# A change to a kernel

A Trainium2 kernel in raw Bass. Each change is traced through the code before it is run; then its result is given, and at the end why.

## The inputs

The reference program's inputs, by name, type and shape:

~~~text
x: float32 [12500, 128]
src: int32 [200000]
dst: int32 [200000]
edge_attr_64: float32 [200000, 64]
edge_type_50: int32 [200000]
edge_type_9: int32 [200000]
L0_gnn_W_msg: float32 [128, 128]
L0_gnn_b_msg: float32 [128]
L0_gnn_edge_embed: float32 [9, 128]
L0_gnn_W_ih: float32 [384, 128]
L0_gnn_W_hh: float32 [384, 128]
L0_gnn_b_ih: float32 [384]
L0_gnn_b_hh: float32 [384]
L1_gnn_W: float32 [128, 128]
L1_gnn_b: float32 [128]
L1_gnn_gamma: float32 [128]
L1_gnn_beta: float32 [128]
L2_gnn_bases: float32 [4, 128, 128]
L2_gnn_comps: float32 [50, 4]
L2_gnn_alpha: float32 [50, 1]
L3_gnn_W_proj_w: float32 [128, 192]
L3_gnn_W_proj_b: float32 [128]
L3_gnn_attn_vec: float32 [4, 32]
L3_gnn_W_out_w: float32 [128, 128]
L3_gnn_W_out_b: float32 [128]
L3_gnn_ln_gamma: float32 [128]
L3_gnn_ln_beta: float32 [128]
~~~

## The kernel

This version passes the check below. Parts that the changes do not touch are left out, as marked.

~~~python
from contextlib import ExitStack
import concourse.bass as bass
from concourse import mybir
P = 128
F = 128
J = 4
GE = P * J
W = 64
U = 4
GB = 8
R = 8
LAG = 2
DEN = 32
# ... lines 14 to 16 left out
B = 2 * SC
Q = 4
WR = F + 4
UNIT = 2 * P
BLOCK = 2 * UNIT
BQ = 6
T9 = 9
T50 = 50
HEADS = 4
# ... lines 26 to 38 left out
ds = bass.ds
# ... lines 40 to 50 left out
        self.NT = -(-n_nodes // P)
# ... lines 52 to 73 left out
def bcast(ap, axis, n):
    ap = ap.unsqueeze(axis)
    shape = list(ap.shape)
    shape[axis] = n
    return ap.broadcast_to(shape)
# ... lines 79 to 86 left out
def setup_phase(nc, S, a, t):
    NB, NGP, NT, N, TR = S.NB, S.NGP, S.NT, S.N, S.NR // P
# ... lines 89 to 94 left out
    with ExitStack() as c:
        sb = lambda n, s, d=F32: c.enter_context(nc.sbuf_tensor(f"setup_{n}", s, d))
# ... lines 97 to 115 left out
        below, cols, type9_cols, part_i = flat(raw["dst"], F32), flat(low, F32), flat(raw["t50"], F32), flat(raw["prev"], I32)
# ... lines 117 to 151 left out
        for j in range(J):
            own = slice(DEN * j, DEN * j + T9)
# ... lines 154 to 156 left out
        def _(sp):
# ... lines 158 to 179 left out
            for q in range(CHUNKS):
                sp.wait_ge(normed, max(0, min(ends[q + 1], NT)))
# ... lines 182 to 198 left out
        def _(act):
# ... lines 200 to 204 left out
            act.wait_ge(n0_step, 1 + NT + 7)
            act.activation(var[:, :], var[:, :], ACT.Sqrt).then_inc(n0_step, 1)
            act.wait_ge(n0_step, 1 + NT + 10)
# ... lines 208 to 232 left out
        def _(v):
# ... lines 234 to 268 left out
            v.wait_ge(n0_step, 1 + NT)
            norm_constants(norm_link, v, stats, mean, var, tmp)
            link(v.tensor_tensor(breaks[:, :, :], prev_f[:, :, :], dst_f[:, :, :], ALU.not_equal))
            v.wait_ge(n0_step, 1 + NT + 8)
# ... lines 273 to 388 left out
def wide_turns(eng, S, t, turn, after):
    turns = S.NGP // U
# ... lines 391 to 400 left out
def pipelined(eng, S, t, stages, in_order=None, after=None):
    turns = S.NGP // U
# ... lines 403 to 430 left out
def with_nodes(eng, S, t, stages, nodes, in_order=None, after=None, at_cut=None):
# ... lines 432 to 441 left out
        for at, node in nodes:
# ... lines 443 to 486 left out
def wide_only(eng, S, t, before, in_order, after=None):
    turns = S.NGP // U
# ... lines 489 to 500 left out
def narrow_only(eng, S, t, before, stages, nodes=(), after=None):
    turns, per_body = -(-S.NGP // B), B // GB
# ... lines 503 to 513 left out
        for at, node in nodes:
# ... lines 515 to 520 left out
    with eng.Else():
# ... lines 522 to 524 left out
        for i in range(min(lead, turns - last)):
            for s in range(B):
                step(i, s)
        if turns - last > lead:
            with eng.Fori(lead, turns - last) as i:
                for s in range(B):
                    step(i, s)
        for i in range(turns - last, ends):
            for s in range(B):
                step(i, s)
        if after is not None:
            after()
def window_start(eng, S, t, g, w):
    if w is None:
        return eng.value_load(t["base"][0:1, ds(g, 1)], min_val=0, max_val=S.N - 1)
    return w * W
def one_hot(v, t, out, g, w, op=ALU.is_equal, columns=None):
    rel = bcast(t["dst_rel"][:, ds(g * J, J)], 2, W)
    window = bcast(t["iota"][:, 0:W] if columns is None else columns[:, 0:W], 1, J)
# ... lines 544 to 546 left out
def bin_hot(v, t, out, g, w, columns):
    own, columns = bcast(t["hi"][:, ds(g * J, J)], 2, columns.shape[1]), bcast(columns, 1, J)
    if w is None:
        return v.tensor_tensor(out, own, columns, ALU.is_equal)
    return v.scalar_tensor_tensor(out, own, t["win_far"][:, ds(w, 1)], columns, ALU.add, ALU.is_equal)
def tiles_of(table, at, n):
    return table.rearrange("(n p) f -> p n f", p=P)[:, ds(at, n), :]
def sum_gru_phase(nc, S, t):
    NGP, NR, PAIRS = S.NGP, S.NR, S.PAIRS
    both = t["big"]
    HI = S.NT
    with ExitStack() as c:
        sb = lambda n, s, d=F32: c.enter_context(nc.sbuf_tensor(f"L0_{n}", s, d))
        sem = lambda n: c.enter_context(nc.semaphore(f"L0_{n}"))
        ps = lambda n, s=[P, 512]: c.enter_context(nc.psum_tensor(f"L0_{n}", s, F32))
# ... lines 562 to 567 left out
        lo_hot, hi_hot = sb("lo_hot", [P, U, J, P], BF16), sb("hi_hot", [P, U, J, HI], BF16)
        none, one_b = sb("none", [P, P], BF16), sb("one_b", [P, 1], BF16)
        PER = S.TABLE // P // NGP
        zeros = sb("zeros", [P, max(F, PER * WR)])
        ps_sum, ps_hist = [ps(f"sum{k}") for k in range(2)], ps("hist")
        idx_ready, multiplied, made, added = sem("idx_ready"), sem("multiplied"), sem("made"), sem("added")
        gathered = [sem(f"gathered{k}") for k in range(R)]
        start, cleared, prep, counts, x_copied = sem("start"), sem("cleared"), sem("prep"), sem("counts"), sem("x_copied")
# ... lines 576 to 584 left out
        ps_msg, ps_h, ps_g, ps_columns = ps("ps_msg"), ps("ps_h"), ps("ps_g", [P, 2, 512]), ps("ps_columns")
# ... lines 586 to 592 left out
        def _(sp):
            sp.dma_start(type9[:, :], t["T9"]).then_inc(prep, 16)
# ... lines 595 to 602 left out
            table = t["sorted"].rearrange("(p n) f -> p (n f)", p=P)
            rest = range(NGP * PER, S.TABLE // P, PER)
            for at in rest:
                many = min(PER, S.TABLE // P - at) * WR
                sp.dma_start(table[:, at * WR:at * WR + many], zeros[:, 0:many]).then_inc(cleared, 16)
            none = zeros[:, 0:F].rearrange("p (n f) -> p n f", f=F)
            for q in range(PADS):
                sp.dma_start(tiles_of(t["H1"], 2 * PAIRS + q, 1), none).then_inc(h_out, 16)
                sp.dma_start(tiles_of(t["X1"], 2 * PAIRS + q, 1), none).then_inc(x_out, 16)
            sp.wait_ge(x_copied, 16 * (1 + (full_n < S.N) + (S.N < 2 * PAIRS * P)))
            def clear(i, r, w, s):
# ... lines 614 to 616 left out
                sp.nop(nofuse=True)
                sp.dma_start(table[:, ds((i * GB + s) * (PER * WR), PER * WR)], zeros[:, 0:PER * WR]).then_inc(cleared, 16)
            def load_turning(m, groups):
                sp.wait_ge(turned, m + 1)
                sp.dma_start(h_a[:, :, :], tiles_of(t["H0"], m * 2, 2)).then_inc(h_in, 16)
            def load_mixing(m, groups):
                sp.wait_ge(dv, m * C + C)
                sp.nop(nofuse=True)
                sp.dma_start(h_b[:, :, :], tiles_of(t["H0"], m * 2, 2)).then_inc(b_in, 16)
                sp.dma_start(x_b[:, :, :], tiles_of(t["X0"], m * 2, 2)).then_inc(b_in, 16)
            def store_x(m, groups):
                sp.wait_ge(dv, m * C + C + 10)
                sp.nop(nofuse=True)
                sp.dma_start(tiles_of(t["X1"], m * 2, 2), x1[:, :, :]).then_inc(x_out, 16)
            def store_h(m, groups):
                sp.wait_ge(acted, m * CA + CA)
                sp.nop(nofuse=True)
                sp.dma_start(tiles_of(t["H1"], m * 2, 2), h1[:, :, :]).then_inc(h_out, 16)
            with_nodes(sp, S, t, [(0, clear)], [(0, load_turning), (4, load_mixing), (12, store_x), (14, store_h)],
                       after=lambda turns: sp.wait_ge(cleared, (turns * GB + len(rest)) * 16))
# ... lines 637 to 639 left out
        def _(pool):
            def gather(i, r, w, s):
# ... lines 642 to 644 left out
                for j in range(J):
                    pool.wait_ge(idx_ready, r * GB + s + 1)
                    pool.nop(nofuse=True)
# ... lines 648 to 686 left out
        def _(v):
            v.memset(both[:, :, :], 0.0).then_inc(added, 1)
            for k in range(2):
                v.memset(ps_sum[k][:, :], 0.0).then_inc(counts, 1)
            v.memset(none[:, :], 0.0).then_inc(counts, 1)
            v.memset(one_b[:, :], 1.0).then_inc(counts, 1)
            v.tensor_copy(ps_columns[:, 0:P], t["iota"][:, :]).then_inc(start, 1)
# ... lines 694 to 697 left out
            v.wait_ge(prep, 16)
            v.wait_ge(start, 3)
            def make_hots(i, r, w, s):
                n, g, k = r * GB + s, i * GB + s, s % U
                v.wait_ge(multiplied, n + 1 + R - U)
                one_hot(v, t, onehot[:, k, :, :], g, w, columns=ps_columns)
                v.tensor_tensor(kind[:, k, :, :], bcast(type9[:, ds(g * J, J)], 2, T9),
                                bcast(ps_columns[:, 0:T9], 1, J), ALU.is_equal)
                v.tensor_tensor(lo_hot[:, k, :, :], bcast(t["lo"][:, ds(g * J, J)], 2, P),
                                bcast(ps_columns[:, 0:P], 1, J), ALU.is_equal)
                bin_hot(v, t, hi_hot[:, k, :, :], g, w, ps_columns[:, 0:HI]).then_inc(made, 1)
            def add(i, r, w, s):
# ... lines 710 to 713 left out
                v.tensor_tensor(both[:, :, ds(at, W)], both[:, :, ds(at, W)],
                                ps_sum[s % 2][:, 0:2 * W].rearrange("p (a n) -> p a n", a=2), ALU.add).then_inc(added, 1)
            def add_bias(m, groups):
                link = Link(v, dv, m * C + C)
                v.wait_ge(gated, m + 2)
                link(v.tensor_tensor(gates[:, :, :], ps_g[:, :, :], bcast(t["gate_b"][:, :], 1, 2), ALU.add))
# ... lines 720 to 753 left out
        def _(pe):
# ... lines 755 to 760 left out
            def multiply(i, r, w, s):
# ... lines 762 to 765 left out
                for j in range(J):
                    pe.matmul(ps_sum[s % 2][:, 0:W], rows[:, q, j, :], onehot[:, k, j, :], start=(j == 0), stop=(j == J - 1))
                for j in range(J):
                    pe.matmul(ps_sum[s % 2][DEN * j:DEN * j + T9, W:2 * W], kind[:, k, j, :], halves[:, k, j, :, 1], start=True, stop=True)
                for j in range(J):
                    mm = pe.matmul(ps_hist[:, 0:HI], lo_hot[:, k, j, :], hi_hot[:, k, j, :],
# ... lines 772 to 807 left out
def normed_sum(v, link, res, i, mean, var, gamma, beta, x_old):
    for k in range(Q):
        at = i * Q + k
# ... lines 811 to 813 left out
    link(v.tensor_tensor(four, four, bcast(gamma[:, :], 1, Q), ALU.mult))
    link(v.tensor_tensor(four, four, bcast(beta[:, :], 1, Q), ALU.add))
    link(v.tensor_tensor(four, four, x_old, ALU.add))
def sum_gcn_phase(nc, S, t):
    NGP, NT, NR, PAIRS = S.NGP, S.NT, S.NR, S.PAIRS
    acc = t["big"]
    with ExitStack() as c:
        sb = lambda n, s, d=F32: c.enter_context(nc.sbuf_tensor(f"L1_{n}", s, d))
        sem = lambda n: c.enter_context(nc.semaphore(f"L1_{n}"))
        ps = lambda n: c.enter_context(nc.psum_tensor(f"L1_{n}", [P, 512], F32))
# ... lines 824 to 826 left out
        HI, NU = S.NT, max(S.SETS) * BQ * 2
        before, past, every = sb("before", [P, P], BF16), sb("past", [P, P], BF16), sb("every", [P, P], BF16)
# ... lines 829 to 836 left out
        ps_sum = [ps(f"sum{k}") for k in range(2)]
        ps_seen, ps_coef, ps_columns = ps("ps_seen"), ps("ps_coef"), ps("ps_columns")
# ... lines 839 to 841 left out
        consts, prep, hot, coeffed, copied, dv = (sem(n) for n in ("consts", "prep", "hot", "coeffed", "copied", "dv"))
# ... lines 843 to 847 left out
        stats, mean, var, tmp, deg = sb("stats", [P, 2, 6]), sb("mean", [P, 2]), sb("var", [P, 2]), sb("tmp", [P, 2]), sb("deg", [P, NT])
# ... lines 849 to 854 left out
        def _(sp):
            sp.wait_ge(degrees, 2)
            for q in range(PADS):
                sp.dma_start(tiles_of(t["HB"], 2 * PAIRS + q, 1), zeros[:, :, :]).then_inc(hb_out, 16)
                sp.dma_start(tiles_of(t["X2"], 2 * PAIRS + q, 1), zeros[:, :, 0:F]).then_inc(x_out, 16)
            def load_ids(i, r, w, s):
                if s % IB == 0:
                    k = s // IB
                    sp.wait_ge(hot, r * GB + s + 1)
                    sp.nop(nofuse=True)
                    sp.dma_start(types[:, k, :, :], bcast(t["rows"][ds(i * GB + s, IB), IDS - 1, :], 0, T50)).then_inc(ids_in[k], 16)
            with_nodes(sp, S, t, [(0, load_ids)], [])
        @block.gpsimd
        def _(pool):
# ... lines 869 to 879 left out
            def gather(i, r, w, s):
                k = s % R
                for j in range(J):
                    pool.wait_ge(idx_ready, r * GB + s + 1)
                    pool.nop(nofuse=True)
# ... lines 885 to 889 left out
        def _(act):
# ... lines 891 to 929 left out
            def load_nodes(m, groups):
                act.wait_ge(node_dv, m * C + 20)
                act.dma_start(h_n[:, :, :], tiles_of(t["H1"], m * 2, 2)).then_inc(h_in, 16)
                act.dma_start(x_n[:, :, :], tiles_of(t["X1"], m * 2, 2)).then_inc(h_in, 16)
            def store_x(m, groups):
                act.wait_ge(node_dv, m * C + C + 18)
                act.dma_start(tiles_of(t["X2"], m * 2, 2), x2[:, :, :]).then_inc(x_out, 16)
            def store_products(m, groups):
                act.wait_ge(finished, m * CF + 2 * CF)
                act.dma_start(tiles_of(t["HB"], m * 2, 2), prod[:, :, :]).then_inc(hb_out, 16)
            def after(turns):
                for k in range(2):
                    act.wait_ge(coef_out[k], turns * 16 + 16)
                act.wait_ge(x_out, (PAIRS + PADS) * 16)
                act.wait_ge(hb_out, (PAIRS + PADS) * 16)
            with_nodes(act, S, t, [(R, give_indices), (0, store_coefficients)],
                       [(-1, load_nodes), (4, root_first), (7, root_second), (7, store_x), (9, normed), (11, copy_turned), (13, copy_first),
                        (15, copy_second), (15, store_products)], after=after)
        @block.vector
        def _(v):
# ... lines 950 to 952 left out
            v.memset(acc, 0.0).then_inc(added, 1)
            prepare = Link(v, prep)
# ... lines 955 to 972 left out
            for q in range(2):
                at = lambda part: bcast(id17[:, IDS + part * BASES + 2 * q:IDS + part * BASES + 2 * q + 2], 1, W)
# ... lines 975 to 980 left out
            v.scalar_tensor_tensor(t["dinv_src"][:, 0:NT], t["deg_src"][:, :], 0.5, deg[:, :], ALU.is_gt, ALU.mult).then_inc(degrees, 1)
            v.wait_ge(degrees, 6)
            v.tensor_copy(ps_columns[:, 0:P], t["iota"][:, :]).then_inc(consts, 1)
            v.wait_ge(planned, 2)
            link(v.tensor_copy(ends[0:HI, :], ps_b[0:HI, 0:2]))
            for k in range(2):
                own = slice(S.FIRST_UNIT[k], S.FIRST_UNIT[k] + NU)
# ... lines 988 to 991 left out
                link(v.tensor_copy(t["unit_col"][0:1, own], col_of[:, k, :]))
# ... lines 993 to 996 left out
            def make_hots(i, r, w, s):
                n, g = r * GB + s, i * GB + s
                v.wait_ge(multiplied, n + 1 + R - U)
                one_hot(v, t, onehot[:, s % U, :, :], g, w, columns=ps_columns).then_inc(made, 1)
            def find_bins(i, r, w, s):
# ... lines 1002 to 1004 left out
                bin_hot(v, t, bins[:, s % U, :, :], g, w, ps_columns[:, 0:HI])
# ... lines 1006 to 1017 left out
            def add(i, r, w, s):
# ... lines 1019 to 1022 left out
                v.tensor_tensor(acc[:, ds(at, W)], acc[:, ds(at, W)], ps_sum[s % 2][:, 0:W], ALU.add).then_inc(added, 1)
            def add_own(m, groups):
# ... lines 1025 to 1027 left out
                link(v.tensor_tensor(aggs[:, :], ps_a[:, 0:2 * P], acc[:, ds(m * (2 * P), 2 * P)], ALU.add), False)
# ... lines 1029 to 1039 left out
            def norm(m, groups):
# ... lines 1041 to 1046 left out
                link(v.tensor_tensor(x2[:, :, :], x2[:, :, :], bcast(t["gcn_gamma"][:, :], 1, 2), ALU.mult))
                link(v.tensor_tensor(x2[:, :, :], x2[:, :, :], bcast(t["gcn_beta"][:, :], 1, 2), ALU.add))
# ... lines 1049 to 1059 left out
            with_nodes(v, S, t, [(3, make_hots), (1, find_bins), (0, find_ranks), (0, add)],
                       [(1, add_own), (3, scale), (5, norm), (6, spread_second), (8, scales)],
                       after=lambda turns: v.wait_ge(ranked, turns * GB))
# ... lines 1063 to 1065 left out
            link(v.scalar_tensor_tensor(place_off[:, :].rearrange("p (g j) -> p g j", j=J), t["hi"][:, cut:].rearrange("p (g j) -> p g j", j=J),
                                        float(HI) - 0.5, bcast(trash[:, :], 1, NGP - S.CUT * GB), ALU.is_gt, ALU.mult))
            link(v.scalar_tensor_tensor(t["place"][:, cut:], place[:, cut:], float(S.BASE[1]), place_off[:, :], ALU.add, ALU.add))
        @block.tensor
        def _(pe):
# ... lines 1071 to 1080 left out
            def begin_chunk(k, groups):
                if groups:
                    pe.wait_ge(ranked, groups)
                pe.matmul(seen, firsts[0:HI, k, :], bcast(lower[0:HI, 0:HI], 1, J), start=True, stop=False, skip_group_check=True)
            def rank_within(i, r, w, s):
# ... lines 1086 to 1088 left out
                for j in range(J - 1):
                    mm = pe.matmul(seen[:, j + 1:J, :], every[:, :], bcast(bins[:, k, j, :], 1, J - 1 - j),
                                   start=False, stop=False, skip_group_check=True)
                mm.then_inc(within, 1)
            def rank_past(i, r, w, s):
# ... lines 1094 to 1096 left out
                for j in range(1, J):
                    pe.matmul(seen[:, 0:j, :], every[:, :], bcast(bins[:, k, j, :], 1, j),
                              start=False, stop=False, skip_group_check=True)
            def find_coefficients(i, r, w, s):
# ... lines 1101 to 1103 left out
                pe.nop(nofuse=True)
                pe.matmul(ps_coef[0:3 * BASES, :], t["relation"][0:T50, :], type_hot[:, s % 2, :], start=True, stop=True).then_inc(coeffed, 1)
            def multiply(i, r, w, s):
# ... lines 1107 to 1110 left out
                for j in range(J):
                    mm = pe.matmul(ps_sum[s % 2][:, 0:W], rows[:, k, j, :], onehot[:, s % U, j, :], start=(j == 0), stop=(j == J - 1))
# ... lines 1113 to 1137 left out
def relation_project_phase(nc, S, t):
    TURNS, WD, DEPTH, SLOTS = S.NTP // Q, F + HEADS, 3, 3
    extra = S.NR // P - S.NTP
    with ExitStack() as c:
        sb = lambda n, s, d=F32: c.enter_context(nc.sbuf_tensor(f"rel_{n}", s, d))
        sem = lambda n: c.enter_context(nc.semaphore(f"rel_{n}"))
        ps = lambda n, s: c.enter_context(nc.psum_tensor(f"rel_{n}", s, F32))
# ... lines 1145 to 1157 left out
        def _(sp):
            for i in range(TURNS):
# ... lines 1160 to 1162 left out
                sp.dma_start(x_q[:, k, :, :], tiles_of(t["X2"], i * Q, Q)).then_inc(loaded[k], 16)
        @block.vector
        def _(v):
# ... lines 1166 to 1179 left out
            def add_bias(i):
                v.wait_ge(pe_done, i * 2 + 2)
                for q in range(0, Q, 2):
                    v.tensor_tensor(prod[:, i % SLOTS, q:q + 2, :], ps_b[:, q:q + 2, 0:WD], bcast(t["proj_b"][:, :], 1, 2), ALU.add).then_inc(dv, 1)
# ... lines 1184 to 1198 left out
        def _(act):
            def store_products(i):
                act.wait_ge(dv, 1 + (i + 1) * E + C + Q // 2 if i < TURNS - 1 else 1 + TURNS * E + Q // 2)
                act.dma_start(tiles_of(t["proj"], i * Q, Q), prod[:, i % SLOTS, :, :]).then_inc(stored[i % SLOTS], 16)
            act.wait_ge(dv, 1)
            for q in range(extra):
                act.dma_start(tiles_of(t["proj"], S.NTP + q, 1), pads[:, :, :]).then_inc(stored[0], 16)
            for i in range(TURNS):
# ... lines 1207 to 1216 left out
                act.dma_start(tiles_of(t["X3"], i * Q, Q), res[:, i % SLOTS, :, :]).then_inc(stored[i % SLOTS], 16)
# ... lines 1218 to 1235 left out
def with_blocks(eng, S, t, stages, blocks, after=None):
    turns = S.NGP // U
    first = S.CUT * GB // U + 2
    assert first + S.SETS[0] < turns
    wide = eng.value_load(t["wide"][0:1, 0:1], min_val=0, max_val=1)
    def step(i, s, at=None, skip=False):
        for ahead, stage in stages:
            n = s + ahead
            if not isinstance(i, int) or 0 <= i * U + n < turns * U:
                stage(i + n // U, i + n // U, None, n % U)
        if at is not None:
            for q in range(BQ * s // U, BQ * (s + 1) // U):
                block_step(at, q, skip=skip)
    def block_step(at, q, done=False, skip=False):
        for behind, block in blocks:
            if (not done or behind > 0) and not (skip and q < behind):
                block(at + (q - behind) // BQ, (q - behind) % BQ)
    def finish(at):
        for behind, block in blocks:
            for q in range(-behind, 0):
                block(at - 1, q % BQ)
    def rows_of(lo, hi):
        for q in range(BQ):
            block_step(lo, q, skip=True)
        with eng.Fori(lo + 1, hi) as i:
            for q in range(BQ):
                block_step(i, q)
        finish(hi)
    with eng.If(wide > 0):
        with eng.Fori(0, turns) as i:
# ... lines 1266 to 1269 left out
        if after is not None:
            after(turns * S.NWIN, 0)
# ... lines 1272 to 1275 left out
    with eng.Else():
# ... lines 1277 to 1281 left out
        if after is not None:
            after(S.CUT * GB // U, 1)
# ... lines 1284 to 1294 left out
        for i in range(first + S.SETS[0], turns):
            for s in range(U):
                step(i, s)
        if after is not None:
            after(turns, 2)
        if blocks:
            rows_of(S.SETS[0], S.SETS[0] + S.SETS[1])
def relation_phase(nc, S, t):
    NGP, R2, R4, R3 = S.NGP, 2, 4, 3
    ROWS, NB = IDS + 3 * BASES, sum(S.SETS) * BQ
    real = S.NG
    acc = t["big"]
    with ExitStack() as c:
        sb = lambda n, s, d=F32: c.enter_context(nc.sbuf_tensor(f"msg_{n}", s, d))
        sem = lambda n: c.enter_context(nc.semaphore(f"msg_{n}"))
        ps = lambda n, s: c.enter_context(nc.psum_tensor(f"msg_{n}", s, F32))
        rows = sb("rows", [ROWS, R4, GE], BF16)
        hb = sb("hb", [P, R4, 2, F])
        node = sb("node", [P, 1])
        node_i = sb("node_i", [P, 1], I32)
        node_w = sb("node_w", [P, S.NWIN])
# ... lines 1316 to 1322 stand in the diff
        loaded, landed = [sem(f"loaded{k}") for k in range(R4)], [sem(f"landed{k}") for k in range(R4)]
        returned = [sem(f"returned{k}") for k in range(R3)]
        dst_spread, prep, spread, mixed = sem("dst_spread"), sem("prep"), sem("spread"), sem("mixed")
        dst_copied, lhs_made, out_copied = sem("dst_copied"), sem("lhs_made"), sem("out_copied")
        hot_made, totalled, gained = sem("hot_made"), sem("totalled"), sem("gained")
        by_tile = lambda ap: ap.rearrange("p (e j) -> p j e", j=J)
        block = c.enter_context(nc.Block())
        @block.sync
        def _(sp):
            def load(i, r, w, s):
                n, g = r * U + s, i * U + s
                sp.wait_ge(spread, n + 1)
                sp.dma_start(rows[:, s, :], t["rows"][ds(g, 1), :, :].rearrange("a m e -> (a m) e")).then_inc(loaded[s], 16)
                at = window_start(sp, S, t, g, w)
                sp.wait_ge(mixed, n + 1)
                sp.dma_start(hb[:, s, :, :].rearrange("p q f -> p (q f)"),
                             t["HB"][ds(at, W), :].rearrange("n (c f) -> (n c) f", c=2)).then_inc(loaded[s], 16)
            def chunk_landed(turns, k):
                skipped = NGP - real if k == 2 else 0
# ... lines 1342 to 1351 stand in the diff
            for k in range(R4):
                for j in range(J):
                    pool.dma_start(out[:, k, j, :], t["HB"][0:P, 0:WR]).then_inc(landed[k], 16)
            def scatter(i, r, w, s):
                if w is None and isinstance(i, int) and i * U + s >= real:
                    return
                if w is not None:
                    pool.wait_ge(landed[s - 1], r * (16 * J) + (16 * J) * (1 + (s > 0)))
                    pool.nop(nofuse=True)
                for j in range(J):
                    pool.wait_ge(out_copied, r * U + s + 1 + R4)
                    pool.nop(nofuse=True)
                    pool.indirect_dma_start(t["sorted"], bass.IndirectOffsetOnAxis(ap=idx[:, s, j:j + 1], axis=0),
                                            out[:, s, j, :], None, **({} if w is None else {"compute_op": ALU.add})).then_inc(landed[s], 16)
            with_blocks(pool, S, t, [(0, scatter)], [])
        @block.scalar
        def _(act):
            act.sem_inc(dst_copied, 1)
            act.sem_inc(out_copied, R4)
            def copy_dst(i, r, w, s):
                n = r * U + s
                act.wait_ge(dst_spread, n + 1)
                act.wait_ge(lhs_made, n + 1)
                act.activation(dst_sp[:, s % R2, :, :], by_tile(ps_dst[:, :]), ACT.Copy).then_inc(dst_copied, 1)
            def copy_out(i, r, w, s):
                n, g = r * U + s, i * U + s
                act.wait_ge(landed[s], r * (16 * J) + 16 * J)
                act.activation(idx[:, s, :], t["place"][:, ds(g * J, J)], ACT.Copy)
                act.activation(out[:, s, :, F:F + 1], t["lo"][:, ds(g * J, J)].rearrange("p (j a) -> p j a", a=1), ACT.Copy)
                act.wait_ge(mixed, n + 1 + R4)
                act.activation(out[:, s, :, 0:F], ps_msg[s % R2][:, :].rearrange("p (j f) -> p j f", j=J), ACT.Copy).then_inc(out_copied, 1)
            with_blocks(act, S, t, [(1, copy_dst), (0, copy_out)], [])
# ... lines 1384 to 1390 stand in the diff
            link(v.tensor_copy(node[:, :], node_i[:, :]))
# ... lines 1392 to 1397 stand in the diff
                v.wait_ge(spread, n + 1 + R4)
                v.wait_ge(mixed, n + 1 + R4 - R2)
                col = node[:, 0:1] if w is None else node_w[:, ds(w, 1)]
                for q in range(2):
                    make = v.scalar_tensor_tensor(lhs[:, s % R2, q, :, :], dst_sp[:, s % R2, :, :], col, by_tile(ps_c[:, q, :]), ALU.is_equal, ALU.mult)
# ... lines 1403 to 1430 stand in the diff
                pe.wait_ge(dst_copied, n + 1)
                pe.matmul(ps_dst[:, :], t["select"][:, 0, :], rows[:, s, :], start=True, stop=True).then_inc(dst_spread, 1)
                pe.wait_ge(lhs_made, n + 1 + R2 - 1)
                pe.matmul(ps_c[:, 0, :], t["select"][:, 3, :], rows[:, s, :], start=True, stop=True)
                pe.matmul(ps_c[:, 1, :], t["select"][:, 4, :], rows[:, s, :], start=True, stop=True).then_inc(spread, 1)
            def mix(i, r, w, s):
                n = r * U + s
                pe.wait_ge(lhs_made, n + 1 + R2)
                pe.wait_ge(out_copied, n + 1 + R4 - R2)
                for j in range(J):
                    for q in range(2):
                        mm = pe.matmul(ps_msg[s % R2][:, j * F:(j + 1) * F], lhs[:, s % R2, q, j, :], hb[:, s, q, :],
                                       start=(q == 0), stop=(q == 1))
                mm.then_inc(mixed, 1)
            def total(i, q):
                b = i * BQ + q
# ... lines 1447 to 1453 stand in the diff
def wide_logit_phase(nc, S, attr, t):
    full, rest = S.E // GE, S.E % GE
    CA = 7
    with ExitStack() as c:
        sb = lambda n, s, d=F32: c.enter_context(nc.sbuf_tensor(f"log_{n}", s, d))
        given = iter(t["sems"][0:20])
        sem = lambda n: next(given)
        ps = lambda n, s: c.enter_context(nc.psum_tensor(f"log_{n}", s, F32))
        most = t["big"][0:2, :, :]
        slot = sb("slot", [P, U, J], I32)
        rows = sb("rows", [P, U, J, F + HEADS])
        at_in, atT = sb("at_in", [P, 2, J * ED]), sb("atT", [P, J * ED])
        xs = sb("xs", [P, 2, J * F])
# ... lines 1467 to 1480 left out
        def _(sp):
# ... lines 1482 to 1498 left out
            def after(turns):
                sp.wait_ge(merged, turns * U + 2)
                sp.dma_start(t["MX"].rearrange("(a b) n -> a b n", a=2), most).then_inc(saved, 16)
                sp.wait_ge(saved, 16)
            wide_turns(sp, S, t, turn, after)
        @block.gpsimd
        def _(pool):
            def gather(i, r, w, s):
                pool.wait_ge(idx_ready, r * U + s + 1)
                pool.nop(nofuse=True)
# ... lines 1509 to 1514 left out
        def _(act):
# ... lines 1516 to 1537 left out
            def after(turns):
                for k in range(2):
                    act.wait_ge(stored[k], turns * (U // 2) * 16 + 16)
            wide_only(act, S, t, before, (give_indices, copy_attributes, store_x), after)
# ... lines 1542 to 1582 left out
        def _(v):
# ... lines 1584 to 1588 left out
            def values(i, r, w, s):
# ... lines 1590 to 1592 left out
                link(v.tensor_tensor(weighed[:, :].rearrange("p (j f) -> p j f", j=J), xs[:, k, :].rearrange("p (j f) -> p j f", j=J),
                                     bcast(t["attn"][:, :], 1, J), ALU.mult), False)
# ... lines 1595 to 1599 left out
                for h in range(HEADS):
                    link(v.scalar_tensor_tensor(val[:, k, h // 2, :, h % 2, :], far[:, :, :], -BIG,
                                                bcast(e.rearrange("p (j h) -> p j h", j=J)[:, :, h], 2, W),
# ... lines 1603 to 1617 left out
def wide_attention_phase(nc, S, t):
    H4 = J * HEADS
    with ExitStack() as c:
        sb = lambda n, s, d=F32: c.enter_context(nc.sbuf_tensor(f"att_{n}", s, d))
        given = iter(t["sems"][20:40])
        sem = lambda n: next(given)
        ps = lambda n: [c.enter_context(nc.psum_tensor(f"att_{n}{k}", [P, 512], F32)) for k in range(2)]
# ... lines 1625 to 1630 left out
        acc, den = t["big"][:, 0, :], t["big"][0:HEADS, 1, :]
        ps_dst, ps_max, ps_node = ps("ps_dst"), ps("ps_max"), ps("ps_node")
        ps_most = c.enter_context(nc.psum_tensor("att_ps_most", [P, 512], F32))
        ps_sum = c.enter_context(nc.psum_tensor("att_ps_sum", [P, 512], F32))
# ... lines 1635 to 1642 left out
        def _(sp):
            edges = t["edges"].rearrange("(g p j) f -> g p (j f)", p=P, j=J)
            def load_most(i, r, w, s):
                at = window_start(sp, S, t, i * U + s, w)
                sp.wait_ge(turned, r * U + s + 1)
                sp.nop(nofuse=True)
                sp.dma_start(most[:, s, :], t["MX"][:, ds(at, W)]).then_inc(most_in[s], 16)
                sp.dma_start(dst_row[:, s, :], t["rows"][ds(i * U + s, 1), 0:2, :].rearrange("a m e -> (a m) e")).then_inc(most_in[s], 16)
            def load(i, r, w, s):
                sp.wait_ge(weighed, r * U + s + 1)
                sp.nop(nofuse=True)
# ... lines 1654 to 1656 left out
        def _(v):
            def before():
                v.memset(acc, 0.0).then_inc(added, 1)
# ... lines 1660 to 1666 left out
            def weigh(i, r, w, s):
# ... lines 1668 to 1672 left out
                v.tensor_tensor(xw[:, s, :, 0:F].rearrange("p j (h d) -> p j h d", d=HD),
                                xe[:, s, :].rearrange("p (j h d) -> p j h d", j=J, d=HD),
                                bcast(xw[:, s, :, F:F + HEADS], 3, HD), ALU.mult).then_inc(weighed, 1)
# ... lines 1676 to 1701 left out
            def add(i, r, w, s):
# ... lines 1703 to 1706 left out
                v.tensor_tensor(acc[:, ds(at, W)], acc[:, ds(at, W)], ps_sum[:, 0:W], ALU.add).then_inc(added, 1)
                v.tensor_tensor(den[:, ds(at, W)], den[:, ds(at, W)], ps_sum[0:HEADS, W:2 * W], ALU.add).then_inc(added, 1)
# ... lines 1709 to 1726 left out
        def _(pe):
# ... lines 1728 to 1740 left out
            def turn_back(i, r, w, s):
# ... lines 1742 to 1744 left out
                pe.nop(nofuse=True)
                pe.transpose(ps_sum[:, 0:W], by_node[:, s % 2, 0:F], t["ident"][0:W, 0:W])
                pe.transpose(ps_sum[0:HEADS, W:2 * W], by_node[:, s % 2, F:F + HEADS], t["ident"][0:W, 0:W]).then_inc(turned_back, 1)
# ... lines 1748 to 1756 left out
            def turn_keys(i, r, w, s):
# ... lines 1758 to 1760 left out
                pe.nop(nofuse=True)
# ... lines 1762 to 1764 left out
def soft_phase(nc, S, attr, t, y):
# ... lines 1766 to 1768 left out
    with ExitStack() as c:
        sb = lambda n, s, d=F32: c.enter_context(nc.sbuf_tensor(f"soft_{n}", s, d))
        given = iter(t["sems"])
        sem = lambda n: next(given)
        ps = lambda n: c.enter_context(nc.psum_tensor(f"soft_{n}", [P, 512], F32))
# ... lines 1774 to 1790 left out
        ps_sum, ps_out = ps("ps_sum"), ps("ps_out")
# ... lines 1792 to 1806 left out
        def _(sp):
            rows_of = attr[0:full * GE, :].rearrange("(g p j) d -> g p (j d)", p=P, j=J)
            def load_breaks(i, s):
                if s % SC == 0:
                    k = s // SC
                    sp.wait_ge(differed, i * 2 + k + 1)
                    sp.dma_start(breaks[:, k, 0:GE], bcast(t["breaks"][ds(i * B + s, SC), :], 0, HEADS)
# ... lines 1814 to 1840 left out
            def load_old(m):
                sp.wait_ge(node_dv, m * C + C)
                sp.dma_start(x3[:, :, :], tiles_of(t["X3"], m * 2, 2)).then_inc(x_in, 16)
            def store(m):
                sp.wait_ge(node_dv, m * C + 2 * C)
                if not isinstance(m, int) or 2 * m + 2 <= full_n:
                    sp.dma_start(tiles_of(y[0:full_n * P, :], m * 2, 2), res[:, :, :]).then_inc(y_out, 16)
# ... lines 1848 to 1852 left out
            def after():
                sp.wait_ge(y_out, 16 * (full_n // 2 + full_n % 2 + bool(rest_n)))
            narrow_only(sp, S, t, before, [(20, load_attributes), (12, load_breaks)],
                        [(-4, load_hidden), (2, load_old), (10, store)], after)
        @block.gpsimd
        def _(pool):
            def gather(i, s):
# ... lines 1860 to 1863 left out
                for j in range(J):
                    pool.wait_ge(idx_ready, i * B + s + 1)
                    pool.nop(nofuse=True)
# ... lines 1867 to 1917 left out
        def _(pe):
# ... lines 1919 to 1951 left out
            def turn_line(i, s):
                if s % SC == SC - 1:
                    pe.wait_ge(scanned, i * 2 + s // SC + 1)
                    pe.wait_ge(weighed, i * B + s // SC * SC + SC)
                    pe.nop(nofuse=True)
                    pe.transpose(ps_weight[s // SC][0:1, 256:256 + SH], upto[:, GE - 1:GE], t["ident"][0:SH, 0:SH]).then_inc(line_turned, 1)
            def turn_start(i, s):
                if s % SC == SC - 1:
                    pe.wait_ge(lined, i * 2 + s // SC + 1)
                    pe.nop(nofuse=True)
                    pe.transpose(ps_weight[s // SC][0:SH, 384:385], line_from[:, :], t["ident"][0:1, 0:1]).then_inc(started, 1)
            def turn_weights(i, s):
                if s % SC == SC - 1:
                    n, k = i * 2 + s // SC, s // SC
                    pe.wait_ge(exped, n * 3 + 6)
                    pe.nop(nofuse=True)
# ... lines 1968 to 1973 left out
            def sums(i, s):
# ... lines 1975 to 1977 left out
                for j in range(J):
                    pe.matmul(ps_sum[:, 0:W], x[:, s, j, 0:F], onehot[:, k, j, :], start=(j == 0), stop=(j == J - 1))
                for j in range(J):
                    mm = pe.matmul(ps_sum[DEN * j:DEN * j + HEADS, W:2 * W], weight[:, q, j, :, g], onehot[:, k, j, :],
# ... lines 1982 to 1995 left out
        def _(v):
            CH = 6
            starts = {}
            def before():
# ... lines 2000 to 2006 left out
                v.tensor_copy(of_feat[:, :].rearrange("q (h d) -> q h d", d=HD), bcast(of_head[:, :], 2, HD)).then_inc(consts, 1)
                v.memset(of_den[:, :], 0.0).then_inc(consts, 1)
                v.memset(both[:, :, :], 0.0).then_inc(chain, 1)
                v.memset(ps_sum[:, :], 0.0).then_inc(consts, 1)
                v.memset(head[:, :], 0.0).then_inc(consts, 1)
                v.wait_ge(consts, 4)
                for j in range(J):
                    own = slice(DEN * j, DEN * j + HEADS)
                    v.tensor_copy(head[own, :].rearrange("h (a d) -> h a d", d=HD), bcast(t["ident"][own, own], 2, HD)).then_inc(consts, 1)
                v.tensor_copy(of_den[:, :].rearrange("q (j c) -> q j c", j=J)[:, :, 0:HEADS], bcast(of_head[:, :], 1, J)).then_inc(consts, 1)
# ... lines 2017 to 2063 left out
            def weigh(i, s):
# ... lines 2065 to 2067 left out
                v.tensor_tensor(onehot[:, k, :, :], bcast(t["dst_rel"][:, ds(n * J, J)], 2, W),
                                bcast(ps_weight[q][:, GE - W:GE], 1, J), ALU.is_equal)
                v.tensor_tensor(x[:, s, :, 0:F].rearrange("p j (h d) -> p j h d", d=HD),
                                x[:, s, :, 0:F].rearrange("p j (h d) -> p j h d", d=HD),
                                bcast(ps_weight[q][:, 0:J * SH].rearrange("p (j h g) -> p j h g", h=HEADS, g=SC)[:, :, :, g], 3, HD), ALU.mult).then_inc(weighed, 1)
# ... lines 2073 to 2079 left out
            def add(i, s):
                n, k = i * B + s, s % 2
                at = starts.pop(s)
                v.wait_ge(summed, n + B + 1)
                v.wait_ge(scaled, n + 1)
                v.tensor_tensor(both[:, :, ds(at, W)], both[:, :, ds(at, W)], ps_sum[:, 0:2 * W].rearrange("p (a n) -> p a n", a=2),
# ... lines 2086 to 2094 left out
            def add_bias(m):
# ... lines 2096 to 2099 left out
                link(v.tensor_tensor(res[:, :, :], ps_out[:, 2 * P:4 * P].rearrange("p (n f) -> p n f", n=2), bcast(t["out_b"][:, :], 1, 2),
# ... lines 2101 to 2107 left out
            def finish(m):
# ... lines 2109 to 2113 left out
                link(v.tensor_tensor(res[:, :, :], res[:, :, :], bcast(t["out_gamma"][:, :], 1, 2), ALU.mult))
                link(v.tensor_tensor(res[:, :, :], res[:, :, :], bcast(t["out_beta"][:, :], 1, 2), ALU.add))
# ... lines 2116 to 2120 left out
def output_phase(nc, S, t, y):
    TURNS = S.NTP // Q
    full, rest = S.N // P, S.N % P
    acc, den = t["big"][:, 0, :], t["big"][:, 1, :]
    with ExitStack() as c:
        sb = lambda n, s, d=F32: c.enter_context(nc.sbuf_tensor(f"out_{n}", s, d))
        sem = lambda n: c.enter_context(nc.semaphore(f"out_{n}"))
        ps = lambda n, s: c.enter_context(nc.psum_tensor(f"out_{n}", s, F32))
# ... lines 2129 to 2139 left out
        def _(sp):
            wide = sp.value_load(t["wide"][0:1, 0:1], min_val=0, max_val=1)
            with sp.If(wide > 0):
                with sp.Fori(0, TURNS) as i:
                    sp.wait_ge(dv, i * C + C)
                    sp.nop(nofuse=True)
# ... lines 2146 to 2148 left out
                    sp.nop(nofuse=True)
                    sp.dma_start(acc[:, ds(i * (Q * F), Q * F)].rearrange("p (n f) -> p n f", f=F), tiles_of(t["X3"], i * Q, Q)
                                 ).then_inc(h_in, 16)
                    sp.wait_ge(h_in, i * 32 + 32)
                    sp.nop(nofuse=True)
# ... lines 2154 to 2158 left out
            with sp.Else():
                sp.nop()
        @block.tensor
        def _(pe):
            wide = pe.value_load(t["wide"][0:1, 0:1], min_val=0, max_val=1)
# ... lines 2164 to 2172 left out
            with pe.Else():
                pe.nop()
        @block.vector
        def _(v):
            wide = v.value_load(t["wide"][0:1, 0:1], min_val=0, max_val=1)
            with v.If(wide > 0):
                v.memset(head[:, :], 0.0).then_inc(dv, 1)
                v.wait_ge(dv, 1)
                for j in range(J):
                    own = slice(DEN * j, DEN * j + HEADS)
                    v.tensor_copy(head[own, :].rearrange("h (a d) -> h a d", d=HD), bcast(t["ident"][own, own], 2, HD)).then_inc(dv, 1)
                v.sem_inc(dv, C - 1 - J)
                with v.Fori(0, TURNS) as i:
                    link = Link(v, dv, i * C + C)
                    cols = ds(i * (Q * P), Q * P)
# ... lines 2188 to 2190 left out
                    link(v.tensor_tensor(aggs[:, :], aggs[:, :], acc[:, cols], ALU.mult))
# ... lines 2192 to 2195 left out
                    link(v.tensor_tensor(four, ps_o[:, :].rearrange("p (n f) -> p n f", n=Q), bcast(t["out_b"][:, :], 1, Q), ALU.add))
# ... lines 2197 to 2207 left out
                with v.Fori(0, TURNS) as i:
                    link2 = Link(v, dv2, i * C2 + C2)
                    v.wait_ge(h_in, i * 32 + 32)
                    normed_sum(v, link2, res, i, mean, var, t["out_gamma"], t["out_beta"],
                               acc[:, ds(i * (Q * F), Q * F)].rearrange("p (n f) -> p n f", f=F))
                    assert link2.n == C2
                v.wait_ge(dv2, TURNS * C2 + C2)
            with v.Else():
                v.nop()
        @block.scalar
        def _(act):
            wide = act.value_load(t["wide"][0:1, 0:1], min_val=0, max_val=1)
# ... lines 2220 to 2222 left out
            with act.Else():
                act.nop()
# ... lines 2225 to 2229 left out
def build_program(nc, a, out, kind="Internal"):
    S = Shapes(a["x"].shape[0], a["src"].shape[0])
    dram = lambda n, s, d=F32: nc.dram_tensor(n, s, d, kind=kind).ap()
    t = {
        "T9": dram("T9", (P, S.NGP * J)),
        "rows": dram("rows", (S.NGP, IDS + 3 * BASES, GE), BF16),
        "sorted": dram("sorted", (S.TABLE, WR)),
# ... lines 2237 to 2248 left out
    with ExitStack() as c:
        sb = lambda n, s, d=F32: c.enter_context(nc.sbuf_tensor(n, s, d))
# ... lines 2251 to 2265 left out
        own = lambda n, s, d=F32: early.enter_context(nc.sbuf_tensor(n, s, d))
# ... lines 2267 to 2278 left out
        with nc.sbuf_tensor("sums_a", [P, 2, S.NR], F32) as t["big"]:
            sum_gru_phase(nc, S, t)
        with nc.sbuf_tensor("place", [P, S.NGP * J], I32) as t["place"]:
            with nc.sbuf_tensor("sums_c", [P, S.NR], F32) as big:
                t["big"] = big[:, :]
                sum_gcn_phase(nc, S, t)
            with nc.sbuf_tensor("sums_r", [P, (S.NT + 3) * F], F32) as big:
# ... lines 2286 to 2289 left out
        with nc.sbuf_tensor("sums_b", [P, 2, S.NR], F32) as t["big"]:
            with nc.sbuf_tensor("logits", [P, S.NGP * J * HEADS], F32) as t["logits"]:
# ... lines 2292 to 2311 left out
~~~

## The check

Each version is built for the chip and then run in the instruction-level simulator with its race detector on. The run must end, and the outputs must be finite and agree with the reference within bounds. A version can fail by a data race, a semaphore race, a deadlock, NaN or inf, wrong values, a read of memory that it has not written, or a refusal by the build. The simulator fills memory that was never written with NaN and refuses most reads of bytes that still belong to an earlier tile.

## Change 1, to the kernel above

~~~diff
--- before.py
+++ after.py
@@ -1316,7 +1316,7 @@
         dst_sp = sb("dst_sp", [P, R2, J, P])
         lhs = sb("lhs", [P, R2, 2, J, P])
         out, idx = sb("out", [P, R4, J, WR]), sb("idx", [P, R4, J], I32)
-        back, lo_hot = sb("back", [P, R3, 4, WR]), sb("lo_hot", [P, R3, 4, P])
+        back, lo_hot = sb("back", [P, R3, 8, WR]), sb("lo_hot", [P, R3, 4, P])
         ps_dst, ps_c = ps("ps_dst", [P, 512]), ps("ps_c", [P, 2, 512])
         ps_msg = [ps(f"ps_msg{k}", [P, 512]) for k in range(R2)]
         ps_sum, ps_columns = [ps(f"ps_sum{k}", [P, 512]) for k in range(R2)], ps("ps_columns", [P, 512])
@@ -1342,10 +1342,11 @@
                 for q in range(R4):
                     sp.wait_ge(landed[q], (turns - (q >= U - skipped)) * (16 * J) + 16 * J)
             def return_rows(i, q):
-                b = i * BQ + q
-                sp.wait_ge(totalled, b + 1)
-                sp.nop(nofuse=True)
-                sp.dma_start(back[:, q % R3, :, :], tiles_of(t["sorted"], b * 4, 4)).then_inc(returned[q % R3], 16)
+                if q % 2 == 0:
+                    b = i * BQ + q
+                    sp.wait_ge(totalled, b + 2)
+                    sp.nop(nofuse=True)
+                    sp.dma_start(back[:, q // 2, :, :], tiles_of(t["sorted"], b * 4, 8)).then_inc(returned[q // 2], 16)
             with_blocks(sp, S, t, [(0, load)], [(0, return_rows)], after=chunk_landed)
         @block.gpsimd
         def _(pool):
@@ -1384,7 +1385,6 @@
         @block.vector
         def _(v):
             link = Link(v, prep)
-            link(v.memset(acc, 0.0), False)
             link(v.tensor_copy(ps_columns[:, 0:P], t["iota"][:, :]), False)
             link(v.tensor_copy(node_i[:, :], t["pcol"][:, :]))
             link(v.tensor_scalar(node_i[:, :], node_i[:, :], 1, None, ALU.arith_shift_right))
@@ -1392,6 +1392,11 @@
             link(v.tensor_scalar(node_w[:, :], t["win0"][:, :], node[:, 0:1], None, ALU.add))
             v.sem_inc(lhs_made, R2)
             v.sem_inc(gained, 2 * R2)
+            cols = {}
+            def clear_sums(turns, k):
+                if k < 2:
+                    v.memset(acc, 0.0).then_inc(prep, 1)
+                    v.wait_ge(prep, link.n + 1)
             def make_lhs(i, r, w, s):
                 n = r * U + s
                 v.wait_ge(dst_copied, n + 2)
@@ -1403,28 +1408,30 @@
                 make.then_inc(lhs_made, 1)
             def find_own(i, q):
                 b = i * BQ + q
-                v.wait_ge(returned[q % R3], (i * (BQ // R3) + q // R3) * 16 + 16)
-                v.wait_ge(totalled, b + 1)
-                own, columns = bcast(back[:, q % R3, :, F], 2, P), bcast(ps_columns[:, 0:P], 1, 4)
+                v.wait_ge(returned[q // 2], i * 16 + 16)
+                v.wait_ge(totalled, b + 1 + BQ - R3)
+                own, columns = bcast(back[:, q // 2, q % 2 * 4:q % 2 * 4 + 4, F], 2, P), bcast(ps_columns[:, 0:P], 1, 4)
                 if t["widely"][0]:
                     make = v.scalar_tensor_tensor(lo_hot[:, q % R3, :, :], columns, float(S.NWIN), own, ALU.mult, ALU.is_equal)
                 else:
                     make = v.tensor_tensor(lo_hot[:, q % R3, :, :], own, columns, ALU.is_equal)
                 make.then_inc(hot_made, 1)
+            def find_columns(i, q):
+                b = i * BQ + q
+                cols[q] = [v.value_load(t["unit_col"][0:1, ds(b * 2 + u, 1)], min_val=0, max_val=(S.NT + 2) * P) for u in range(2)]
             def gain(i, q):
                 b = i * BQ + q
-                for u in range(2):
-                    at = v.value_load(t["unit_col"][0:1, ds(b * 2 + u, 1)], min_val=0, max_val=(S.NT + 2) * P)
-                    v.wait_ge(totalled, b + 1 + R3)
+                for u, at in enumerate(cols.pop(q)):
+                    v.wait_ge(totalled, b + 1 + BQ)
                     v.wait_ge(gained, b * 2 + u + 2 * R2)
                     v.tensor_tensor(acc[:, ds(at, P)], acc[:, ds(at, P)], ps_sum[q % R2][:, u * P:(u + 1) * P], ALU.add).then_inc(gained, 1)
-            with_blocks(v, S, t, [(0, make_lhs)], [(0, find_own), (2, gain)])
+            with_blocks(v, S, t, [(0, make_lhs)], [(2, find_columns), (0, find_own), (2, gain)], after=clear_sums)
             v.wait_ge(gained, 2 * NB + 2 * R2)
         @block.tensor
         def _(pe):
             pe.sem_inc(spread, R4)
             pe.sem_inc(mixed, R4)
-            pe.sem_inc(totalled, R3)
+            pe.sem_inc(totalled, BQ)
             def spread_rows(i, r, w, s):
                 n = r * U + s
                 pe.wait_ge(loaded[s], r * 32 + 32)
@@ -1447,7 +1454,7 @@
                 pe.wait_ge(hot_made, b + 1)
                 pe.wait_ge(gained, 2 * b + 2)
                 for k in range(4):
-                    mm = pe.matmul(ps_sum[q % R2][:, k // 2 * P:(k // 2 + 1) * P], lo_hot[:, q % R3, k, :], back[:, q % R3, k, 0:F],
+                    mm = pe.matmul(ps_sum[q % R2][:, k // 2 * P:(k // 2 + 1) * P], lo_hot[:, q % R3, k, :], back[:, q // 2, q % 2 * 4 + k, 0:F],
                                    start=(k % 2 == 0), stop=(k % 2 == 1))
                 mm.then_inc(totalled, 1)
             with_blocks(pe, S, t, [(1, spread_rows), (0, mix)], [(0, total)])
~~~

### Trace

1. Hunks in order.
- `back` grows from `[P, R3, 4, WR]` to `[P, R3, 8, WR]`.
- `return_rows` acts on even `q` only, loads 8 tiles into slot `q // 2`, and waits `totalled >= b + 2`.
- The opening memset of `acc` leaves the `link` chain, and `clear_sums` performs it as the vector engine's `after` callback.
- `find_own` reads the half-slots and has new `returned` and `totalled` thresholds.
- `find_columns` takes the register loads out of `gain`, and `gain` waits for `b + 1 + BQ`.
- The block list becomes `[(2, find_columns), (0, find_own), (2, gain)]`.
- The seed of `totalled` goes from R3 = 3 to BQ = 6.
- `total` indexes `back[:, q // 2, q % 2 * 4 + k, 0:F]`.

2. Space and shape. `back` was 3·4·132·4 = 6336 bytes per partition and is now 12672. The phase's other printed large buffers are rows 4096, hb 4096, dst_sp 4096, lhs 8192, out 8448 and lo_hot 6144, so with `back` about 48 KB. The kernel-wide persistent tensors are in left-out lines, so the total cannot be formed. The growth is about 6 KB. Here `big` is one `(S.NT + 3) * F` array, where another phase carries `[P, 2, S.NR]` plus `logits`. No PSUM tensor changes: 1 + 2 + 2 + 2 + 1 = 8 banks, as before.

3. Does the 8-tile load hit the right rows? For i = 0, q = 0, b = 0, tiles 0 to 7 go to slot 0. Block 0 uses entries 0 to 3 and block 1 uses entries 4 to 7. For q = 2, tiles 8 to 15 go to slot 1, and for q = 4, tiles 16 to 23 go to slot 2. BQ = 6 is even, so a pair never crosses a row `i`. Sets are whole rows of `i` (`rows_of(S.SETS[0], S.SETS[0] + S.SETS[1])`), so a load never reaches into the set whose scatters may still run. The last pair has b = NB - 2 and ends at tile 4·NB, exactly where the last old load ended. Source and destination are both 128 partitions × 8 × 132, with the partition in dim 0.

4. Can the load overwrite live rows of `back`? Slot 0 at block b held b-6 and b-5. With the seed 6, total(b-5) brings `totalled` to 6 + (b-4) = b + 2, which is the threshold. For i = 1, b = 6: the wait is for 8, so blocks 0 and 1 are totalled. For i = 0, q = 4: the wait is 6, met by the seed. The other reader, find_own(b-5), is behind `pe.wait_ge(hot_made, b + 1)` in the same total, so `totalled` covers it too. The overwrite is ordered after both readers.

5. Semaphore `returned`. Each slot receives one DMA of 16 per `i`, so row i ends at 16·(i+1), which is what `i * 16 + 16` asks. The DMA page of the Trainium skill warns that two DMAs in flight on one semaphore can fill each other's count. Here the next DMA on a slot is issued only after `totalled` shows the second block of the pair done, and that follows the vector's wait on the previous DMA. One transfer per semaphore is in flight, so partial counts cannot mix. PE reads `back` only after `hot_made`, whose producer waited for `returned`. For odd q the wait repeats a value already met.

6. `lo_hot` has three slots by `q % R3`. Block b overwrites what total(b-3) reads; that total brings the count to 6 + b - 2 = b + 4, and the code waits for `b + 1 + BQ - R3` = b + 4. For b = 3 that is 7: seed plus total(0). It matches exactly.

7. `gain` and PSUM. total(b) complete gives 6 + b + 1 = `b + 1 + BQ`. On the other side PE waits `gained >= 2 * b + 2`; with a seed of 4, gain(b-2) complete gives 4 + 2(b-1) = 2b + 2. Bank `q % R2` is thus not shared in time. For b = 0 and 1 the seed meets it. Every printed user of `totalled` (sp, find_own, gain) was rescaled to the new seed.

8. Do register values survive from `find_columns` to `gain`? Within `block_step` at q, the order is find_columns(q-2), find_own(q), gain(q-2). At q = 0 of row i both delayed entries take (i-1, 4). `cols[4]` is written and popped in the same body, so nothing crosses a loop edge. With `skip` both drop out for q < 2. In `finish`, the loop over blocks gives columns 4, columns 5, then gain 4, gain 5; the dictionary keys are separate and four values are live. That is the most register pressure added. The soft phase's `starts.pop(s)` holds values in the same style, but the register limit is not printed. `unit_col` is written only in the earlier phase, and the index range `b * 2 + u` is unchanged.

9. Is `acc` cleared before the first gain and never after one? `with_blocks` calls `after` with k = 0 in the wide branch, k = 1 and 2 in the narrow. `k < 2` makes one memset per path. sp uses the same callback to guard DRAM rows by `landed` before `return_rows`, so in the shared function it must precede the blocks; the lines around it are left out, but the k = 2 call is visibly before `rows_of`. In the narrow branch the k = 1 call precedes the left-out interleaved loop. Once set 0 has gained, no second memset occurs.

10. The threshold `link.n + 1`. `Link` is left out. `assert link2.n == C2` shows that `n` counts linked instructions, and `prep` starts a fresh chain here. Instructions are built before `link` receives them, so its wait follows the instruction. After the last link on `node_w`, `prep` equals `link.n`, and the memset takes it to `link.n + 1`. The wait is met only after the memset completes, which orders the first read of `acc`. The removed memset had no wait of its own (`False`), and the next linked copies still reach their wait. No printed line on another engine waits on this phase's `prep`.

11. Could the wider load deadlock? At row i, q = 0, sp needs total(b-5), block (i-1, 1), whose rows arrived with (i-1, 0). That is an earlier step on PE and vector, and looser than the old requirement of total(b-3). The DMA covering b+1 is issued at b, before find_own(b+1). At q = 1 find_own needs total(b-3), also from an earlier block. total(b) needs gain(b-2), which vector issues in its q iteration after find_own(b), and find_own(b) needs total(b-3) and the DMA of its pair; nothing circles. During the memset other engines merely pause. In the tail, `finish` performs the last two gains, reaching `2 * NB + 2 * R2`.

12. Operands. `own` becomes `[P, 4]` broadcast to `[P, 4, P]`, matching `columns` and `lo_hot`. PE operands stay fp32 `[P, P]` at partition 0, and the output width is unchanged.

13. Weighing. No printed line yields a fault. The riskiest new access is the 8-tile overwrite of a `back` slot, closed by `sp.wait_ge(totalled, b + 2)` against the seed of 6. Remaining doubt lies in the unseen space total, in the registers live in `finish`, and in the hidden position of the k = 0/1 callback. The forecast is a pass.

Verdict before the run: it passes the check (chance of passing: 88 in 100).

### Result

The version passed the check. It also gave the right result on a Trainium2 chip.

## Why change 1 passed

A near version deadlocked:

~~~text
DeadlockException: Deadlock detected!
simulate(): machine quiescent with 10 timeline(s) still parked — deadlock:
  The program has branches, so an instruction said to be still to come may never run.
  Core 0: DVE is stuck at I-12501 (EventSemaphore, just before kernel.py:1406): msg_prep (Sem234) is 6 and must be >= 7. DVE I-11891 (Memset, kernel.py:1398) would have added 1, but DVE has gone past it and it hasn't run.
  Core 0: PE is stuck at I-14105 (Matmult, kernel.py:1440): msg_lhs_made (Sem238) is 210 and must be >= 211. DVE I-12504 (TensorScalarPtr, kernel.py:1406) would add 1, but comes 3 instructions after I-12501, where DVE is stuck; 23 more instructions would add to it.
[cut]
~~~

From that version to this one:

~~~diff
--- before.py
+++ after.py
@@ -1396,5 +1396,6 @@
             def clear_sums(turns, k):
                 if k < 2:
-                    link(v.memset(acc, 0.0))
+                    v.memset(acc, 0.0).then_inc(prep, 1)
+                    v.wait_ge(prep, link.n + 1)
             def make_lhs(i, r, w, s):
                 n = r * U + s
~~~

The easiest place to break was the clear of `acc`. `clear_sums` is called while both branches of `with_blocks` are built: k = 0 under `eng.If(wide > 0)` and k = 1 under `eng.Else()`. Only one branch runs.

The near version used `link(v.memset(acc, 0.0))`. Five linked instructions stand before it: `ps_columns`, `node_i` copied, `node_i` shifted, `node` and `node_w`. At build the first call would raise the Python count to 6 and the second to 7, while a run executes one memset. This fits the message: `msg_prep` "is 6 and must be >= 7", and Memset I-11891 "would have added 1, but DVE has gone past it". That it is the untaken branch's memset is likely, since the message does not name the branch. PE's park on `msg_lhs_made` follows from the stuck DVE.

The passing lines are `v.memset(acc, 0.0).then_inc(prep, 1)` and `v.wait_ge(prep, link.n + 1)`. They never advance `link.n`, so both branches wait for 5 + 1 = 6, which either memset alone supplies. The deciding rule comes from the code and the message: a build-time count advances in every branch built, a semaphore only in the branch run. `Link` itself is left out.

The trace in hindsight. The forecast was right. Step 10 decided the new wait: `prep` equals `link.n`, then the memset makes it `link.n + 1`. Together with step 9's "one memset per path" this closes the clear. Neither step says that both branches are built, and that an advancing count would have hung the second, so the real trap was closed but not named; step 13 ranked the `back` overwrite highest instead. Steps 2, 8, 9 and 10 leaned on left-out lines: the space total, the register limit, the place of the k = 0/1 callback and `Link`. The passing result settles that the build had the space and registers, and that the callback's position held for the case tested.

To carry over. When an instruction with a build-time semaphore count is moved into a callback that is built in both arms of a runtime `If`/`Else`, check that its wait equals what the one arm that runs can supply, and that building the first arm does not raise the second arm's threshold.
